# RWKV-style block: layer norm, WKV attention and Hadamard-rotated gated feed-forward

A Trainium2 kernel in raw Bass, and a series of changes to it. Each change is traced through the code, then its result is given.

The kernel walks 8192 tokens in 16 chunks of 512, with chunk 0 and the last chunk written out and the middle ones in a loop on TensorE, ScalarE and VectorE; the sync engine also writes out chunk 1, and GpSimd loops from chunk 2 to the last. Inside the chunks TensorE multiplies fp32 operands held as a float32r high part and a low part, with three products each, into four `banks` and four `acc` tiles. ScalarE makes the high parts, exponentials and evacuations; VectorE makes low parts, the normalisation and the `wkv` scans; GpSimd takes the inverse root, some butterflies and some low parts; the sync engine issues the DMAs. In chunk 0 the 64 weight units are split into `ring` and `resident`, and all but the four of `EARLY` are stored to `split_units`; later chunks stream 52 units through the four `ring` slots and keep 12 in `resident`. Semaphores order the engines, those of the chunk loop counting a fixed number per chunk, and `att`, `tmp`, `pab` and the late `resident` buffers reuse the bytes of `fly`.

## The inputs

The reference program's inputs, by name, type and shape:

~~~text
L0_attn_x: float32 [4, 2048, 512]
L0_attn_mu_r: float32 [512]
L0_attn_mu_k: float32 [512]
L0_attn_mu_v: float32 [512]
L0_attn_wkv_w: float32 [512]
L0_attn_wkv_u: float32 [512]
L0_attn_Wr: float32 [512, 512]
L0_attn_Wk: float32 [512, 512]
L0_attn_Wv: float32 [512, 512]
L0_attn_Wo: float32 [512, 512]
L0_ffn_W1: float32 [2048, 512]
L0_ffn_W2: float32 [512, 2048]
L0_ffn_W3: float32 [2048, 512]
~~~

## The kernel

This version passes the check below.

~~~python
from contextlib import ExitStack
import concourse.bass as bass
import numpy as np
from concourse import mybir
B, T, C, H = 4, 2048, 512, 2048
P = 128
N = 512
CHUNKS = B * T // N
CHUNKS_PER_ROW = T // N
KT = C // P
TT = N // P
FT = H // P
EPS = 1e-5
START = -1e38
LAG = 2
RING = 4
RAW = 4
MIX_AHEAD = 3
HID_SLOTS = 3
FLIP_AT = 12
def unit_order():
    order = [(q, kt) for q in ("k", "v", "r") for kt in range(KT)]
    for j in range(FT):
        order += [("w1", j), ("w3", j)]
        if j >= LAG:
            order.append(("w2", j - LAG))
        c, behind = divmod(j - 5, 4)
        if behind == 0 and c >= 0:
            order.append(("wo", c))
    return order + [("w2", FT - 2), ("wo", KT - 1), ("w2", FT - 1)]
UNITS = unit_order()
UNIT_AT = {u: n for n, u in enumerate(UNITS)}
NU = len(UNITS)
RESIDENT = [u for u in UNITS if u[0] != "w2"][1::4]
RESIDENT_AT = {u: n for n, u in enumerate(RESIDENT)}
EARLY = RESIDENT[:4]
STREAMED = [u for u in UNITS if u not in RESIDENT_AT]
STREAMED_AT = {u: n for n, u in enumerate(STREAMED)}
TURNS = len(STREAMED) // RING
assert len(STREAMED) % RING == 0
SPLIT_AHEAD = 4
BY_POOL = [u for u in UNITS[12:] if u[0] in ("w2", "w3")]
BY_DVE = [u for u in UNITS if u not in BY_POOL]
RAW_ORDER = [u for u in UNITS if u[0] != "w2"]
STORED = [u for u in UNITS if u not in EARLY]
POOL_COLUMNS, DVE_COLUMNS = slice(0, 304), slice(304, C)
def in_slot(units, slot):
    return [u for u in units if u not in EARLY and UNIT_AT[u] % RING == slot]
def split_in_step(j):
    return [u for u in units_of_step(j + 1) if UNIT_AT[u] >= 14]
def units_of_step(j):
    return [u for u in UNITS[12:] if (
        j == (u[1] if u[0] in ("w1", "w3") else min(u[1] + LAG, FT) if u[0] == "w2"
              else min(4 * u[1] + 5, FT)))]
def build(nc, x, w_units, vectors, hadamard, identity, out):
    f32, f32r = mybir.dt.float32, mybir.dt.float32r
    ALU, ACT = mybir.AluOpType, mybir.ActivationFunctionType
    split = nc.dram_tensor("split_units", [NU, P, 2 * C], f32, kind="Internal").ap()
    x_v = x.rearrange("(s t p) c -> s p t c", t=TT, p=P)
    out_v = out.rearrange("(s t p) c -> s p t c", t=TT, p=P)
    ctx = ExitStack()
    with ctx:
        def sb(name, shape, dt=f32, stack=ctx):
            return stack.enter_context(nc.sbuf_tensor(name, shape, dt))
        def sem(name):
            return ctx.enter_context(nc.semaphore(name))
        ident = sb("ident", [P, P])
        had = sb("had", [P, P])
        vec = sb("vec", [P, 5, KT])
        one_less_mu = sb("one_less_mu", [P, 3, KT])
        decay = sb("decay", [P, KT])
        exp_w = sb("exp_w", [P, KT])
        keep = sb("keep", [P, CHUNKS + 1])
        keep3 = sb("keep3", [P, 3 * (CHUNKS + 1)])
        reset3 = sb("reset3", [P, 3 * (CHUNKS + 1)])
        half = sb("half", [P, TT])
        carry = sb("carry", [P, KT, 3])
        carry_kept = sb("carry_kept", [P, 3])
        stats = sb("stats", [P, TT, 6])
        mean_var = sb("mean_var", [P, TT, 2])
        var_eps = sb("var_eps", [P, TT])
        rstd = sb("rstd", [P, TT])
        banks = [ctx.enter_context(nc.psum_tensor(f"bank{i}", [P, N], f32)) for i in range(4)]
        acc = [ctx.enter_context(nc.psum_tensor(f"acc{i}", [P, C], f32)) for i in range(TT)]
        xn = sb("xn", [P, TT, C])
        xt = sb("xt", [P, KT, N + 1])
        xs = sb("xs", [P, 2, KT, N], f32r)
        mixf = [sb(f"mixf{i}", [P, N]) for i in range(MIX_AHEAD)]
        mix = [sb(f"mix{i}", [P, 2, N], f32r) for i in range(MIX_AHEAD)]
        kvr = sb("kvr", [P, 3, KT, N])
        hidf = [sb(f"hidf{i}", [P, N]) for i in range(HID_SLOTS - 1)]
        hid = [sb(f"hid{i}", [P, 2, N], f32r) for i in range(HID_SLOTS)]
        raw = [sb(f"raw{i}", [P, C]) for i in range(RAW)]
        ring = [sb(f"ring{i}", [P, 2, C], f32r) for i in range(RING)]
        res = sb("res", [P, TT, C])
        resident = [sb(f"resident{i}", [P, 2, C], f32r) for i in range(len(EARLY))]
        with ExitStack() as early:
            fly = [sb(f"fly{i}", [P, FT, C], f32, early) for i in range(2)]
        att = [sb(f"att{i}", [P, 2, N], f32r) for i in range(2)]
        tmp = [sb(f"tmp{i}", [P, N]) for i in range(7)]
        pab = sb("pab", [P, 3, N + 1])
        hidf.append(sb(f"hidf{HID_SLOTS - 1}", [P, N]))
        resident += [sb(f"resident{i}", [P, 2, C], f32r) for i in range(len(EARLY), len(RESIDENT))]
        per = {}
        def counted(name, n):
            s = sem(name)
            per[s.name] = n
            return s
        ident_loaded = sem("ident_loaded")
        vec_loaded = sem("vec_loaded")
        had_loaded = sem("had_loaded")
        const_made = sem("const_made")
        decay_made = sem("decay_made")
        x0_loaded = [sem(f"x0_loaded{i}") for i in range(TT)]
        w2_loaded = [sem(f"w2_loaded{i}") for i in range(4)]
        raw_loaded = [sem(f"raw_loaded{i}") for i in range(RAW)]
        late_loaded = sem("late_loaded")
        unit_stored = [sem(f"unit_stored{i}") for i in range(RING)]
        x_loaded = counted("x_loaded", 16)
        res_loaded = counted("res_loaded", 16)
        out_stored = counted("out_stored", 16)
        slot_loaded = [counted(f"slot_loaded{i}", 16 * TURNS) for i in range(RING)]
        w2_psum = sem("w2_psum")
        w2_copied = sem("w2_copied")
        fly_dve = sem("fly_dve")
        fly_pool = sem("fly_pool")
        unit_hi = sem("unit_hi")
        lo_dve, lo_pool = sem("lo_dve"), sem("lo_pool")
        unit_done = counted("unit_done", NU)
        rkv_bank = counted("rkv_bank", 9)
        xt_psum = counted("xt_psum", KT)
        acc_tile = counted("acc_tile", TT - 1)
        kvr_ready = counted("kvr_ready", 12)
        mix_prev = counted("mix_prev", 12)
        mix_hi = counted("mix_hi", 12)
        xs_hi = counted("xs_hi", KT)
        xt_copied = counted("xt_copied", KT)
        wkv_exp = counted("wkv_exp", 16)
        gate_tanh = counted("gate_tanh", FT)
        hid_hi = counted("hid_hi", FT)
        att_hi = counted("att_hi", KT)
        mix_full = counted("mix_full", 12)
        mix_lo = counted("mix_lo", 12)
        xs_lo = counted("xs_lo", KT)
        exp_arg = counted("exp_arg", 16)
        hid_full = counted("hid_full", FT)
        hid_lo = counted("hid_lo", FT)
        att_full = counted("att_full", KT)
        att_lo = counted("att_lo", KT)
        out_ready = counted("out_ready", TT)
        var_ready = counted("var_ready", 1)
        xn_ready = counted("xn_ready", TT)
        shift_ready = counted("shift_ready", 1)
        vec_step = sem("vec_step")
        rstd_ready = counted("rstd_ready", 1)
        def wait(eng, s, t, k):
            value = t * per[s.name] + k
            if not isinstance(value, int) or value > 0:
                eng.wait_ge(s, value)
        def wait_unit(eng, t, unit):
            wait(eng, unit_done, t, UNIT_AT[unit] + 1)
        def wait_item(eng, t, n):
            wait(eng, unit_done, t, n + 1 if n >= 0 else n + 13 - NU)
        block = ctx.enter_context(nc.Block())
        def over_chunks(eng, chunk):
            chunk(0)
            with eng.Fori(1, CHUNKS - 1) as t:
                chunk(t)
            chunk(CHUNKS - 1)
        def is_last(t):
            return isinstance(t, int) and t == CHUNKS - 1
        def place(unit):
            return resident[RESIDENT_AT[unit]] if unit in EARLY else ring[UNIT_AT[unit] % RING]
        def source(unit):
            return fly[1][:, unit[1], :] if unit[0] == "w2" else raw[RAW_ORDER.index(unit) % RAW][:, :]
        def wait_split(eng, unit):
            if unit in BY_POOL:
                eng.wait_ge(lo_pool, BY_POOL.index(unit) + 1)
            else:
                eng.wait_ge(lo_dve, BY_DVE.index(unit) + 1)
        @block.sync
        def _(sp):
            def rows(a, t):
                return a[bass.ds(t * N, N), :].rearrange("(t p) c -> p t c", p=P)
            def load_x(t):
                wait(sp, xt_psum, t - 1, KT)
                sp.dma_start(xn[:, :, :], rows(x, t)).then_inc(x_loaded, 16)
            def load_residual(t):
                wait(sp, out_stored, t - 1, 16)
                sp.dma_start(res[:, :, :], rows(x, t)).then_inc(res_loaded, 16)
            def store(t):
                wait(sp, out_ready, t, TT)
                sp.dma_start(rows(out, t), res[:, :, :]).then_inc(out_stored, 16)
            def load_raw(m):
                if m >= RAW:
                    wait_split(sp, RAW_ORDER[m - RAW])
                name, i = RAW_ORDER[m]
                sp.dma_start(raw[m % RAW][:, :], w_units[name][i]).then_inc(raw_loaded[m % RAW], 16)
            def first_chunk():
                for n, unit in enumerate(UNITS):
                    wait_split(sp, unit)
                    if unit not in EARLY:
                        sp.dma_start(split[n].rearrange("p (a c) -> p a c", a=2),
                                     ring[n % RING][:, :, :].bitcast(f32)).then_inc(unit_stored[n % RING], 16)
                    if unit in RAW_ORDER and RAW_ORDER.index(unit) + RAW < len(RAW_ORDER):
                        load_raw(RAW_ORDER.index(unit) + RAW)
                    if unit == ("w1", 1):
                        load_x(1)
                    if unit == ("w1", 6):
                        load_residual(0)
            def chunk(t):
                second = isinstance(t, int) and t == 1
                for n, unit in enumerate(STREAMED):
                    if second and n < RING:
                        wait(sp, unit_done, 0, UNIT_AT[in_slot(UNITS, n)[-1]] + 1)
                    else:
                        wait(sp, unit_done, t, UNIT_AT[STREAMED[n - RING]] + 1 - (NU if n < RING else 0))
                    sp.dma_start(ring[n % RING][:, :, :].bitcast(f32),
                                 split[UNIT_AT[unit]].rearrange("p (a c) -> p a c", a=2))\
                        .then_inc(slot_loaded[n % RING], 16)
                    if second and n < len(RESIDENT) - len(EARLY):
                        late = RESIDENT[len(EARLY) + n]
                        sp.dma_start(resident[len(EARLY) + n][:, :, :].bitcast(f32),
                                     split[UNIT_AT[late]].rearrange("p (a c) -> p a c", a=2))\
                            .then_inc(late_loaded, 16)
                    if n == 4 and not is_last(t):
                        load_x(t + 1)
                    if n == 9:
                        store(t - 1)
                    if n == 20:
                        load_residual(t)
            sp.dma_start(ident[:, :], identity).then_inc(ident_loaded, 16)
            for tt in range(TT):
                sp.dma_start(xn[:, tt, :], x[tt * P:(tt + 1) * P, :]).then_inc(x0_loaded[tt], 16)
            sp.dma_start(had[:, :], hadamard).then_inc(had_loaded, 16)
            sp.dma_start(vec[:, :, :], vectors).then_inc(vec_loaded, 16)
            for i in range(4):
                sp.dma_start(fly[0][:, 4 * i:4 * i + 4, :],
                             w_units["w2"][4 * i:4 * i + 4].rearrange("j p c -> p j c")).then_inc(w2_loaded[i], 16)
            for m in range(RAW):
                load_raw(m)
            first_chunk()
            for i in range(RING):
                sp.wait_ge(unit_stored[i], 16 * len(in_slot(UNITS, i)))
            chunk(1)
            with sp.Fori(2, CHUNKS - 1) as t:
                chunk(t)
            chunk(CHUNKS - 1)
            store(CHUNKS - 1)
            wait(sp, out_stored, CHUNKS - 1, 16)
        def butterflies(eng, done, half_stage, cols):
            stage, difference = divmod(half_stage, 2)
            h = 2 ** stage
            view = "p (g two h) c -> p g two h c"
            src, dst = (fly[(stage + i) % 2][:, :, :].rearrange(view, two=2, h=h) for i in (1, 0))
            if not stage:
                eng.wait_ge(w2_copied, FT)
            elif not difference:
                eng.wait_ge(done, 2 * stage)
            for g in range(FT // (2 * h)):
                last = eng.tensor_tensor(dst[:, g, difference, :, cols], src[:, g, 0, :, cols],
                                         src[:, g, 1, :, cols], ALU.subtract if difference else ALU.add)
            last.then_inc(done, 1)
        @block.gpsimd
        def _(pool):
            def inverse_root(t):
                wait(pool, var_ready, t, 1)
                pool.tensor_tensor(rstd[:, :], var_eps[:, :], half[:, :], ALU.pow).then_inc(rstd_ready, 1)
            pool.wait_ge(const_made, 1)
            inverse_root(0)
            for i in range(8):
                butterflies(pool, fly_pool, i, POOL_COLUMNS)
            for i, unit in enumerate(BY_POOL):
                pool.wait_ge(unit_hi, UNIT_AT[unit] + 1)
                if unit == ("w2", 0):
                    pool.wait_ge(fly_dve, 8)
                    pool.wait_ge(fly_pool, 8)
                pool.tensor_tensor(place(unit)[:, 1, :], source(unit), place(unit)[:, 0, :].bitcast(f32),
                                   ALU.subtract).then_inc(lo_pool, 1)
                if unit == [u for u in split_in_step(TT + 2) if u in BY_POOL][-1]:
                    inverse_root(1)
            with pool.Fori(2, CHUNKS) as t:
                inverse_root(t)
        @block.tensor
        def _(pe):
            def weights(t, unit):
                if isinstance(t, int) and t == 0:
                    wait_split(pe, unit)
                    return place(unit)
                if unit in RESIDENT_AT:
                    if isinstance(t, int) and t == 1 and unit not in EARLY:
                        pe.wait_ge(late_loaded, 16 * (len(RESIDENT) - len(EARLY)))
                    return resident[RESIDENT_AT[unit]]
                n = STREAMED_AT[unit]
                wait(pe, slot_loaded[n % RING], t - 1, 16 * (n // RING + 1))
                return ring[n % RING]
            def transposes(t, kts, into):
                wait(pe, xn_ready, t, TT)
                for kt in kts:
                    for tt in range(TT):
                        last = pe.transpose(banks[into + kt % 2][:, tt * P:(tt + 1) * P],
                                            xn[:, tt, kt * P:(kt + 1) * P], ident[:, :])
                    last.then_inc(xt_psum, 1)
            def rkv_item(t, n):
                q, kt = divmod(n, KT)
                w = weights(t, UNITS[n])
                m_in = mix[n % MIX_AHEAD]
                wait(pe, mix_hi, t, n + 1)
                wait(pe, mix_lo, t, n + 1)
                for m in range(KT):
                    if kt == 0:
                        if q == 0 and m % 2 == 0:
                            wait(pe, hid_full, t - 1, FT - 1 + m // 2)
                        elif q:
                            wait(pe, kvr_ready, t, KT * (q - 1) + m + 1)
                    col = slice(m * P, (m + 1) * P)
                    pe.matmul(banks[m][:, :], w[:, 0, col], m_in[:, 0, :], start=kt == 0, stop=False)
                    pe.matmul(banks[m][:, :], w[:, 1, col], m_in[:, 0, :], start=False, stop=False)
                    last = pe.matmul(banks[m][:, :], w[:, 0, col], m_in[:, 1, :], start=False,
                                     stop=kt == KT - 1)
                    if m == KT - 1:
                        last.then_inc(unit_done, 1)
                    elif kt == KT - 1:
                        last.then_inc(rkv_bank, 1)
            def up(t, j):
                b = 2 * (j % 2)
                if j == 0:
                    wait(pe, kvr_ready, t, 10)
                    wait(pe, xs_hi, t, KT)
                    wait(pe, xs_lo, t, KT)
                elif j == 1:
                    wait(pe, kvr_ready, t, 12)
                else:
                    wait(pe, hid_full, t, j - 1)
                if j in (FLIP_AT + 1, FLIP_AT + 2) and not is_last(t):
                    wait(pe, xt_copied, t + 1, 2 * (j - FLIP_AT))
                for n, name in enumerate(("w1", "w3")):
                    w = weights(t, (name, j))
                    for kt in range(KT):
                        col = slice(kt * P, (kt + 1) * P)
                        pe.matmul(banks[b + n][:, :], w[:, 0, col], xs[:, 0, kt, :], start=kt == 0, stop=False)
                        pe.matmul(banks[b + n][:, :], w[:, 1, col], xs[:, 0, kt, :], start=False, stop=False)
                        last = pe.matmul(banks[b + n][:, :], w[:, 0, col], xs[:, 1, kt, :], start=False,
                                         stop=kt == KT - 1)
                    last.then_inc(unit_done, 1)
            def down(t, unit, a, first=False, final=False):
                w = weights(t, unit)
                for tt in range(TT):
                    col = slice(tt * P, (tt + 1) * P)
                    if first:
                        wait(pe, out_ready, t - 1, tt + 1)
                    pe.matmul(acc[tt][:, :], a[:, 0, col], w[:, 0, :], start=first, stop=False)
                    pe.matmul(acc[tt][:, :], a[:, 1, col], w[:, 0, :], start=False, stop=False)
                    last = pe.matmul(acc[tt][:, :], a[:, 0, col], w[:, 1, :], start=False, stop=final)
                    if tt == TT - 1:
                        last.then_inc(unit_done, 1)
                    elif final:
                        last.then_inc(acc_tile, 1)
            def ffn_down(t, j):
                wait(pe, hid_hi, t, j + 1)
                wait(pe, hid_lo, t, j + 1)
                down(t, ("w2", j), hid[j % HID_SLOTS], first=j == 0, final=j == FT - 1)
            def att_down(t, c):
                wait(pe, att_hi, t, c + 1)
                wait(pe, att_lo, t, c + 1)
                down(t, ("wo", c), att[c % 2])
            def chunk(t):
                for n in range(12):
                    rkv_item(t, n)
                for j in range(FT):
                    up(t, j)
                    if j in (FLIP_AT, FLIP_AT + 1) and not is_last(t):
                        wait(pe, hid_full, t, j)
                        transposes(t + 1, (0, 1) if j == FLIP_AT else (2, 3), 2 - 2 * (j % 2))
                    if j >= LAG:
                        ffn_down(t, j - LAG)
                    if j >= 5 and j % 4 == 1:
                        att_down(t, (j - 5) // 4)
                ffn_down(t, FT - 2)
                att_down(t, KT - 1)
                ffn_down(t, FT - 1)
            pe.wait_ge(ident_loaded, 16)
            transposes(0, (0, 1), 2)
            transposes(0, (2, 3), 0)
            pe.wait_ge(had_loaded, 16)
            for j in range(FT):
                pe.wait_ge(w2_loaded[j // 4], 16)
                if j >= TT:
                    pe.wait_ge(w2_copied, j + 1 - TT)
                pe.matmul(acc[j % TT][:, :], had[:, :], fly[0][:, j, :], start=True, stop=True).then_inc(w2_psum, 1)
            over_chunks(pe, chunk)
        @block.scalar
        def _(act):
            def mix_first(t, n):
                q, kt = divmod(n, KT)
                if n == 0:
                    wait(act, xt_copied, t, KT)
                    wait(act, shift_ready, t, 1)
                wait(act, mix_lo, t, n + 1 - MIX_AHEAD)
                act.activation(mixf[n % MIX_AHEAD][:, :], xt[:, kt, 0:N], ACT.Copy,
                               scale=one_less_mu[:, q, kt:kt + 1]).then_inc(mix_prev, 1)
            def mix_second(t, n):
                wait(act, mix_full, t, n + 1)
                wait_item(act, t, n - MIX_AHEAD)
                act.activation(mix[n % MIX_AHEAD][:, 0, :], mixf[n % MIX_AHEAD][:, :],
                               ACT.Copy).then_inc(mix_hi, 1)
            def evacuate(t, q):
                for m in range(KT):
                    if m < KT - 1:
                        wait(act, rkv_bank, t, 3 * q + m + 1)
                    else:
                        wait_item(act, t, 4 * q + 3)
                    if q == 0 and m == 0:
                        wait(act, att_full, t - 1, KT)
                    act.activation(kvr[:, q, m, :], banks[m][:, :], ACT.Tanh if q == 2 else ACT.Copy,
                                   scale=0.5 if q == 2 else 1.0).then_inc(kvr_ready, 1)
            def copy_xt(t, kts, bank):
                wait(act, shift_ready, t, 1)
                for kt in kts:
                    wait(act, xt_psum, t, kt + 1)
                    act.activation(xt[:, kt, 1:N + 1], banks[bank + kt % 2][:, :],
                                   ACT.Copy).then_inc(xt_copied, 1)
            def split_hi(unit):
                n = UNIT_AT[unit]
                if unit[0] == "w2":
                    act.wait_ge(fly_dve, 8)
                    act.wait_ge(fly_pool, 8)
                else:
                    m = RAW_ORDER.index(unit)
                    act.wait_ge(raw_loaded[m % RAW], 16 * (m // RAW + 1))
                before = in_slot(UNITS[:n], n % RING)
                if unit not in EARLY and before:
                    act.wait_ge(unit_done, UNIT_AT[before[-1]] + 1)
                    act.wait_ge(unit_stored[n % RING], 16 * len(before))
                act.activation(place(unit)[:, 0, :], source(unit), ACT.Copy,
                               scale=0.5 if unit[0] == "wo" else 1.0).then_inc(unit_hi, 1)
            def exponentials(t, c):
                for i, a in enumerate((0, 1, 4, 5)):
                    wait(act, exp_arg, t, 4 * c + i + 1)
                    act.activation(tmp[a][:, :], tmp[a][:, :], ACT.Exp).then_inc(wkv_exp, 1)
            def chunk(t):
                first = isinstance(t, int) and t == 0
                wait(act, unit_done, t, UNIT_AT[("w3", FT - 1)] + 1 - NU)
                for kt in range(KT):
                    act.activation(xs[:, 0, kt, :], xt[:, kt, 1:N + 1], ACT.Copy).then_inc(xs_hi, 1)
                mix_first(t, MIX_AHEAD)
                for n in range(12):
                    if n % KT == KT - 1:
                        evacuate(t, n // KT)
                    if n + MIX_AHEAD < 12:
                        mix_second(t, n + MIX_AHEAD)
                    if n + MIX_AHEAD + 1 < 12:
                        mix_first(t, n + MIX_AHEAD + 1)
                    if first and n < 10:
                        split_hi(UNITS[n + SPLIT_AHEAD])
                exponentials(t, 0)
                for j in range(FT):
                    f = hidf[j % HID_SLOTS]
                    wait_unit(act, t, ("w1", j))
                    wait(act, hid_lo, t, j + 1 - HID_SLOTS)
                    act.activation(f[:, :], banks[2 * (j % 2)][:, :], ACT.Tanh, scale=0.5)\
                        .then_inc(gate_tanh, 1)
                    if j in (FLIP_AT, FLIP_AT + 1) and not is_last(t):
                        copy_xt(t + 1, (0, 1) if j == FLIP_AT else (2, 3), 2 - 2 * (j % 2))
                    wait(act, hid_full, t, j + 1)
                    wait(act, unit_done, t, UNIT_AT[("w2", (j - HID_SLOTS) % FT)] + 1
                         - (NU if j < HID_SLOTS else 0))
                    act.activation(hid[j % HID_SLOTS][:, 0, :], f[:, :], ACT.Copy).then_inc(hid_hi, 1)
                    if first:
                        for unit in split_in_step(j):
                            split_hi(unit)
                    c, stage = divmod(j + 1, 4)
                    if stage == 0 and c < KT:
                        exponentials(t, c)
                    if stage == 3:
                        wait(act, att_full, t, c + 1)
                        wait(act, unit_done, t, UNIT_AT[("wo", (c - 2) % KT)] + 1 - (NU if c < 2 else 0))
                        act.activation(att[c % 2][:, 0, :], tmp[6][:, :], ACT.Copy).then_inc(att_hi, 1)
                if not is_last(t):
                    mix_first(t + 1, 0)
                    for n in range(MIX_AHEAD):
                        if n + 1 < MIX_AHEAD:
                            mix_first(t + 1, n + 1)
                        mix_second(t + 1, n)
            act.wait_ge(vec_loaded, 16)
            act.activation(exp_w[:, :], vec[:, 3, :], ACT.Exp).then_inc(decay_made, 1)
            act.wait_ge(decay_made, 1)
            act.activation(decay[:, :], exp_w[:, :], ACT.Copy, scale=-1.0).then_inc(decay_made, 1)
            act.wait_ge(const_made, 2)
            copy_xt(0, (0, 1), 2)
            copy_xt(0, (2, 3), 0)
            mix_first(0, 0)
            for n in range(MIX_AHEAD):
                if n + 1 < MIX_AHEAD:
                    mix_first(0, n + 1)
                mix_second(0, n)
            for j in range(FT):
                act.wait_ge(w2_psum, j + 1)
                act.activation(fly[1][:, j, :], acc[j % TT][:, :], ACT.Copy,
                               scale=0.5 / float(np.sqrt(H))).then_inc(w2_copied, 1)
            for unit in UNITS[:SPLIT_AHEAD]:
                split_hi(unit)
            over_chunks(act, chunk)
        @block.vector
        def _(dve):
            steps = [0, 0]
            def step(ins):
                steps[0] += 1
                ins.then_inc(vec_step, 1)
                return steps[0]
            def wait_step(base, k):
                dve.wait_ge(vec_step, base + k)
            def token_stats(t, tt):
                if isinstance(t, int) and t == 0:
                    dve.wait_ge(x0_loaded[tt], 16)
                elif tt == 0:
                    wait(dve, x_loaded, t - 1, 16)
                return step(dve.bn_stats(stats[:, tt, :], xn[:, tt, :]))
            def token_mean_var(tt):
                return step(dve.bn_aggr(mean_var[:, tt, :], stats[:, tt, :]))
            def add_eps(base, ready):
                wait_step(base, ready)
                dve.tensor_scalar(var_eps[:, :], mean_var[:, :, 1], EPS, None, ALU.add).then_inc(var_ready, 1)
            def normalise(t, tt):
                wait(dve, rstd_ready, t, 1)
                dve.tensor_scalar(xn[:, tt, :], xn[:, tt, :], mean_var[:, tt, 0:1], rstd[:, tt:tt + 1],
                                  ALU.subtract, ALU.mult).then_inc(xn_ready, 1)
            def mix_item(t, n):
                q, kt = divmod(n, KT)
                f = mixf[n % MIX_AHEAD]
                wait(dve, mix_prev, t, n + 1)
                dve.scalar_tensor_tensor(f[:, :], xt[:, kt, 1:N + 1], vec[:, q, kt:kt + 1], f[:, :],
                                         ALU.mult, ALU.add).then_inc(mix_full, 1)
            def mix_rest(t, n):
                f, m = mixf[n % MIX_AHEAD], mix[n % MIX_AHEAD]
                wait(dve, mix_hi, t, n + 1)
                dve.tensor_tensor(m[:, 1, :], f[:, :], m[:, 0, :].bitcast(f32), ALU.subtract)\
                    .then_inc(mix_lo, 1)
            def mix_items(t, first, end):
                mix_item(t, first)
                for n in range(first + 1, end):
                    mix_item(t, n)
                    mix_rest(t, n - 1)
                mix_rest(t, end - 1)
            def shift(t):
                dve.tensor_scalar(xt[:, :, 0:1], xt[:, :, N:N + 1],
                                  keep[:, bass.ds(t, 1)], None, ALU.mult).then_inc(shift_ready, 1)
            def wkv(t, base, c, stage, at):
                k, v, th = (kvr[:, q, c, :] for q in range(3))
                before = [pab[:, i, 0:N] for i in range(3)]
                after = [pab[:, i, 1:N + 1] for i in range(3)]
                w, u = decay[:, c:c + 1], vec[:, 4, c:c + 1]
                if stage == 0:
                    if c == 0:
                        wait(dve, kvr_ready, t, 12)
                    step(dve.tensor_copy(pab[:, :, 0], carry[:, c, :]))
                    top = step(dve.tensor_tensor_scan(after[0], w.to_broadcast([P, N]), k,
                                                      carry[:, c, 0:1], ALU.add, ALU.max))
                    wait_step(base, top)
                    dve.scalar_tensor_tensor(tmp[0][:, :], before[0], w, after[0], ALU.add,
                                             ALU.subtract).then_inc(exp_arg, 1)
                    peak = step(dve.scalar_tensor_tensor(tmp[3][:, :], k, u, before[0], ALU.add, ALU.max))
                    dve.tensor_tensor(tmp[1][:, :], k, after[0], ALU.subtract).then_inc(exp_arg, 1)
                    wait_step(base, peak)
                    dve.tensor_tensor(tmp[4][:, :], before[0], tmp[3][:, :], ALU.subtract).then_inc(exp_arg, 1)
                    dve.scalar_tensor_tensor(tmp[5][:, :], k, u, tmp[3][:, :], ALU.add,
                                             ALU.subtract).then_inc(exp_arg, 1)
                elif stage == 1:
                    wait(dve, wkv_exp, t, 4 * c + 4)
                    ev = step(dve.tensor_tensor(tmp[2][:, :], tmp[1][:, :], v, ALU.mult))
                    at["den"] = step(dve.tensor_tensor_scan(after[2], tmp[0][:, :], tmp[1][:, :],
                                                            carry[:, c, 2:3], ALU.mult, ALU.add))
                    wait_step(base, ev)
                    at["num"] = step(dve.tensor_tensor_scan(after[1], tmp[0][:, :], tmp[2][:, :],
                                                            carry[:, c, 1:2], ALU.mult, ALU.add))
                    at["ev"] = step(dve.tensor_tensor(tmp[3][:, :], tmp[5][:, :], v, ALU.mult))
                elif stage == 2:
                    wait_step(base, at["ev"])
                    d = step(dve.tensor_tensor(tmp[2][:, :], tmp[4][:, :], before[2], ALU.mult))
                    n = step(dve.tensor_tensor(tmp[6][:, :], tmp[4][:, :], before[1], ALU.mult))
                    wait_step(base, d)
                    at["d"] = step(dve.tensor_tensor(tmp[2][:, :], tmp[2][:, :], tmp[5][:, :], ALU.add))
                    wait_step(base, n)
                    at["n"] = step(dve.tensor_tensor(tmp[6][:, :], tmp[6][:, :], tmp[3][:, :], ALU.add))
                else:
                    wait_step(base, at["n"])
                    r = step(dve.reciprocal(tmp[2][:, :], tmp[2][:, :]))
                    kept = step(dve.tensor_tensor(carry_kept[:, :], pab[:, :, N],
                                                  keep3[:, bass.ds(t * 3 + 3, 3)], ALU.mult))
                    wait_step(base, r)
                    y = step(dve.tensor_tensor(tmp[6][:, :], tmp[6][:, :], tmp[2][:, :], ALU.mult))
                    wait_step(base, kept)
                    step(dve.tensor_tensor(carry[:, c, :], carry_kept[:, :],
                                           reset3[:, bass.ds(t * 3 + 3, 3)], ALU.add))
                    wait_step(base, y)
                    dve.scalar_tensor_tensor(tmp[6][:, :], th, 1.0, tmp[6][:, :], ALU.add,
                                             ALU.mult).then_inc(att_full, 1)
            def att_rest(t, c):
                wait(dve, att_hi, t, c + 1)
                dve.tensor_tensor(att[c % 2][:, 1, :], tmp[6][:, :], att[c % 2][:, 0, :].bitcast(f32),
                                  ALU.subtract).then_inc(att_lo, 1)
            def split_lo(unit):
                if unit in BY_POOL:
                    return
                dve.wait_ge(unit_hi, UNIT_AT[unit] + 1)
                dve.scalar_tensor_tensor(place(unit)[:, 1, :], source(unit), 0.5 if unit[0] == "wo" else 1.0,
                                         place(unit)[:, 0, :].bitcast(f32), ALU.mult,
                                         ALU.subtract).then_inc(lo_dve, 1)
            def chunk(t):
                steps[0] = 0
                first = isinstance(t, int) and t == 0
                base = t * STEPS + steps[1]
                at = {}
                if not first:
                    wait_step(base, 0)
                mix_item(t, MIX_AHEAD)
                for n in range(MIX_AHEAD, 12):
                    if n + 1 < 12:
                        mix_item(t, n + 1)
                    mix_rest(t, n)
                    if n == 7:
                        for kt in range(KT):
                            wait(dve, xs_hi, t, kt + 1)
                            dve.tensor_tensor(xs[:, 1, kt, :], xt[:, kt, 1:N + 1],
                                              xs[:, 0, kt, :].bitcast(f32), ALU.subtract).then_inc(xs_lo, 1)
                    if first:
                        split_lo(UNITS[n + SPLIT_AHEAD - MIX_AHEAD])
                        if n >= 4:
                            butterflies(dve, fly_dve, n - 4, DVE_COLUMNS)
                if first:
                    split_lo(UNITS[13])
                    dve.wait_ge(fly_pool, 8)
                    dve.wait_ge(fly_dve, 8)
                wkv(t, base, 0, 0, at)
                for j in range(FT):
                    f, h, b = hidf[j % HID_SLOTS], hid[j % HID_SLOTS], 2 * (j % 2)
                    wait(dve, gate_tanh, t, j + 1)
                    g = step(dve.scalar_tensor_tensor(f[:, :], f[:, :], 1.0, banks[b][:, :], ALU.add, ALU.mult))
                    wait_unit(dve, t, ("w3", j))
                    wait_step(base, g)
                    dve.tensor_tensor(f[:, :], f[:, :], banks[b + 1][:, :], ALU.mult).then_inc(hid_full, 1)
                    if first:
                        for unit in split_in_step(j):
                            split_lo(unit)
                    c, stage = divmod(j + 1, 4)
                    if stage == 0:
                        att_rest(t, c - 1)
                    if c < KT:
                        wkv(t, base, c, stage, at)
                    if not is_last(t):
                        if 1 < j <= TT + 1:
                            at["mean_var"] = token_mean_var(j - 2)
                        if 1 <= j <= TT:
                            token_stats(t + 1, j - 1)
                        if j == TT + 2:
                            add_eps(base, at["mean_var"])
                        if TT + 3 <= j < 2 * TT + 3:
                            normalise(t + 1, j - TT - 3)
                        if j == 2 * TT + 3:
                            shift(t + 1)
                    wait(dve, hid_hi, t, j + 1)
                    dve.tensor_tensor(h[:, 1, :], f[:, :], h[:, 0, :].bitcast(f32), ALU.subtract)\
                        .then_inc(hid_lo, 1)
                if not is_last(t):
                    mix_items(t + 1, 0, MIX_AHEAD)
                wait(dve, res_loaded, t, 16)
                for tt in range(TT):
                    if tt < TT - 1:
                        wait(dve, acc_tile, t, tt + 1)
                    else:
                        wait(dve, unit_done, t, NU)
                    dve.tensor_tensor(res[:, tt, :], res[:, tt, :], acc[tt][:, :], ALU.add)\
                        .then_inc(out_ready, 1)
                if not is_last(t):
                    assert steps[0] == STEPS, steps
            dve.memset(half[:, :], -0.5).then_inc(const_made, 1)
            for table, value in ((keep, 1.0), (keep3, 1.0), (reset3, 0.0), (carry, 0.0)):
                at0 = step(dve.memset(table[:], value))
            wait_step(0, at0)
            rows = CHUNKS_PER_ROW
            step(dve.memset(keep[:, 0:CHUNKS + 1:rows], 0.0))
            step(dve.memset(keep3[:, :].rearrange("p (s a) -> p s a", a=3)[:, 0:CHUNKS + 1:rows, :], 0.0))
            step(dve.memset(reset3[:, :].rearrange("p (s a) -> p s a", a=3)[:, 0:CHUNKS + 1:rows, 0], START))
            step(dve.memset(carry[:, :, 0], START))
            dve.wait_ge(vec_loaded, 16)
            dve.tensor_scalar(one_less_mu[:, :, :], vec[:, 0:3, :], -1.0, 1.0, ALU.mult, ALU.add)\
                .then_inc(const_made, 1)
            dve.wait_ge(decay_made, 2)
            for tt in range(TT):
                wait_step(0, token_stats(0, tt))
                done = token_mean_var(tt)
            add_eps(0, done)
            for tt in range(TT):
                normalise(0, tt)
            dve.memset(xt[:, :, 0], 0.0).then_inc(shift_ready, 1)
            steps[1] = steps[0]
            mix_items(0, 0, MIX_AHEAD)
            for unit in UNITS[:SPLIT_AHEAD]:
                split_lo(unit)
            over_chunks(dve, chunk)
STEPS = 15 * KT + FT + 2 * TT
def _square_units(w):
    return np.ascontiguousarray(w.T).reshape(KT, P, C)
def _up_units(w):
    return np.ascontiguousarray(w.reshape(FT, P, KT, P).transpose(0, 3, 2, 1)).reshape(FT, P, KT * P)
def kernel(L0_attn_x, L0_attn_mu_r, L0_attn_mu_k, L0_attn_mu_v, L0_attn_wkv_w, L0_attn_wkv_u,
           L0_attn_Wr, L0_attn_Wk, L0_attn_Wv, L0_attn_Wo, L0_ffn_W1, L0_ffn_W2, L0_ffn_W3):
    import concourse.bacc as bacc
    from concourse.bass_utils import run_bass_kernel_spmd
    weights = {
        "k": _square_units(np.asarray(L0_attn_Wk)), "v": _square_units(np.asarray(L0_attn_Wv)),
        "r": _square_units(np.asarray(L0_attn_Wr)), "wo": _square_units(np.asarray(L0_attn_Wo)),
        "w1": _up_units(np.asarray(L0_ffn_W1)), "w3": _up_units(np.asarray(L0_ffn_W3)),
        "w2": np.ascontiguousarray(np.asarray(L0_ffn_W2).T).reshape(FT, P, C),
    }
    vectors = np.stack([np.asarray(v).reshape(KT, P).T for v in
                        (L0_attn_mu_k, L0_attn_mu_v, L0_attn_mu_r, L0_attn_wkv_w, L0_attn_wkv_u)], axis=1)
    hadamard = np.ones((1, 1), np.float32)
    while len(hadamard) < P:
        hadamard = np.block([[hadamard, hadamard], [hadamard, -hadamard]])
    arrays = {
        "x": np.ascontiguousarray(np.asarray(L0_attn_x).reshape(B * T, C)),
        "vectors": np.ascontiguousarray(vectors),
        "hadamard": np.ascontiguousarray(hadamard, np.float32),
        "identity": np.eye(P, dtype=np.float32),
    } | {f"units_{n}": w for n, w in weights.items()}
    nc = bacc.Bacc("TRN2", target_bir_lowering=False, num_devices=1)
    ap = {n: nc.dram_tensor(n, a.shape, mybir.dt.from_np(a.dtype), kind="ExternalInput").ap()
          for n, a in arrays.items()}
    out = nc.dram_tensor("out", (B * T, C), mybir.dt.float32, kind="ExternalOutput").ap()
    build(nc, ap["x"], {n: ap[f"units_{n}"] for n in weights}, ap["vectors"], ap["hadamard"],
          ap["identity"], out)
    r = run_bass_kernel_spmd(nc, [arrays], core_ids=[0])
    return r.results[0]["out"].reshape(B, T, C)
~~~

## The check

Each version is built for the chip and then run in the instruction-level simulator with its race detector on. The run must end, and the outputs must be finite and agree with the reference within bounds. A version can fail by a data race (a PSUM bank conflict among them), a semaphore race, a deadlock, NaN or inf, wrong values, a read of memory that it has not written, or a refusal by the build. The simulator fills memory that was never written with NaN and refuses most reads of bytes that still belong to an earlier tile.

## Change 1, to the kernel above

~~~diff
--- before.py
+++ after.py
@@ -432,8 +432,7 @@
                 if unit not in EARLY and before:
                     act.wait_ge(unit_done, UNIT_AT[before[-1]] + 1)
                     act.wait_ge(unit_stored[n % RING], 16 * len(before))
-                act.activation(place(unit)[:, 0, :], source(unit), ACT.Copy,
-                               scale=0.5 if unit[0] == "wo" else 1.0).then_inc(unit_hi, 1)
+                act.activation(place(unit)[:, 0, :], source(unit), ACT.Copy).then_inc(unit_hi, 1)
             def exponentials(t, c):
                 for i, a in enumerate((0, 1, 4, 5)):
                     wait(act, exp_arg, t, 4 * c + i + 1)
~~~

`split_hi` now copies the high part of every unit unscaled, dropping the factor 0.5 for `wo`, while `split_lo` is unchanged. Two things are to be checked: whether the two halves of `place(unit)` for `wo` still sum to half the weight, and whether the three products in `down`, which omit low times low, give the attention output within bounds for those halves.

`BY_POOL` holds only `w2` and `w3`, so VectorE makes the low part of `wo`. Its high part h is now the weight w written as float32r. `split_lo` forms 0.5 * w - h, so the low part l lies near -0.5 * w and is no longer a small residue. Still h + l is 0.5 * w, short only of the rounding of l. All other units had scale 1.0 in both lines, so the half is kept.

With A and a the high and low parts of `att`, `down` adds A*h, a*h and A*l, which is (A + a)(h + l) - a*l. Here a is what one float32r write left of `tmp[6]`, and l has the size of the wanted factor. The missing a*l is therefore one rounding step of the wanted product, and the rounding of l adds one more. Even if float32r kept only the eight significant bits of bf16, each would be at most 2^-8 of the product, together under one percent. The attention output keeps its factor and loses only precision.

Verdict: it passes the check.

Result: the version passed the check.

## Change 2, on top of change 1

~~~diff
--- before.py
+++ after.py
@@ -39,11 +39,10 @@
 TURNS = len(STREAMED) // RING
 assert len(STREAMED) % RING == 0
 SPLIT_AHEAD = 4
-BY_POOL = [u for u in UNITS[12:] if u[0] in ("w2", "w3")]
-BY_DVE = [u for u in UNITS if u not in BY_POOL]
+BY_DVE, BY_POOL = UNITS[:14], UNITS[14:]
 RAW_ORDER = [u for u in UNITS if u[0] != "w2"]
 STORED = [u for u in UNITS if u not in EARLY]
-POOL_COLUMNS, DVE_COLUMNS = slice(0, 304), slice(304, C)
+POOL_COLUMNS, DVE_COLUMNS = slice(0, 288), slice(288, C)
 def in_slot(units, slot):
     return [u for u in units if u not in EARLY and UNIT_AT[u] % RING == slot]
 def split_in_step(j):
@@ -587,7 +586,8 @@
                     kept = step(dve.tensor_tensor(carry_kept[:, :], pab[:, :, N],
                                                   keep3[:, bass.ds(t * 3 + 3, 3)], ALU.mult))
                     wait_step(base, r)
-                    y = step(dve.tensor_tensor(tmp[6][:, :], tmp[6][:, :], tmp[2][:, :], ALU.mult))
+                    y = step(dve.scalar_tensor_tensor(tmp[6][:, :], tmp[6][:, :], 0.5, tmp[2][:, :],
+                                                      ALU.mult, ALU.mult))
                     wait_step(base, kept)
                     step(dve.tensor_tensor(carry[:, c, :], carry_kept[:, :],
                                            reset3[:, bass.ds(t * 3 + 3, 3)], ALU.add))
@@ -599,12 +599,9 @@
                 dve.tensor_tensor(att[c % 2][:, 1, :], tmp[6][:, :], att[c % 2][:, 0, :].bitcast(f32),
                                   ALU.subtract).then_inc(att_lo, 1)
             def split_lo(unit):
-                if unit in BY_POOL:
-                    return
                 dve.wait_ge(unit_hi, UNIT_AT[unit] + 1)
-                dve.scalar_tensor_tensor(place(unit)[:, 1, :], source(unit), 0.5 if unit[0] == "wo" else 1.0,
-                                         place(unit)[:, 0, :].bitcast(f32), ALU.mult,
-                                         ALU.subtract).then_inc(lo_dve, 1)
+                dve.tensor_tensor(place(unit)[:, 1, :], source(unit), place(unit)[:, 0, :].bitcast(f32),
+                                  ALU.subtract).then_inc(lo_dve, 1)
             def chunk(t):
                 steps[0] = 0
                 first = isinstance(t, int) and t == 0
@@ -617,7 +614,7 @@
                     if n + 1 < 12:
                         mix_item(t, n + 1)
                     mix_rest(t, n)
-                    if n == 7:
+                    if n == 10:
                         for kt in range(KT):
                             wait(dve, xs_hi, t, kt + 1)
                             dve.tensor_tensor(xs[:, 1, kt, :], xt[:, kt, 1:N + 1],
@@ -638,9 +635,6 @@
                     wait_unit(dve, t, ("w3", j))
                     wait_step(base, g)
                     dve.tensor_tensor(f[:, :], f[:, :], banks[b + 1][:, :], ALU.mult).then_inc(hid_full, 1)
-                    if first:
-                        for unit in split_in_step(j):
-                            split_lo(unit)
                     c, stage = divmod(j + 1, 4)
                     if stage == 0:
                         att_rest(t, c - 1)
~~~

GpSimd takes the low parts of all units from 14 on, the 0.5 for `wo` moves into `wkv`, the butterfly columns divide at 288, and the `xs` low parts move to `n == 10`. Two things are to be checked: whether 0.5 reaches the attention output exactly once, and whether GpSimd's `unit_hi` and `var_ready` waits are all met without needing its own later low parts.

In the version it starts from, `split_hi` copies `wo` unscaled. The `wo` units are 28, 41, 54 and 62, all in `UNITS[14:]`, so GpSimd writes source minus high part and the halves sum to the whole weight. `y` multiplies by 0.5 and the reciprocal, and the last line of `wkv` multiplies by `th` + 1, with `th` the tanh of half the receptance. That is one sigmoid, so 0.5 enters once.

ScalarE raises `unit_hi` in the order of `UNITS`. It splits the units of step j + 1 during step j, which needs only products of step j or below, and `split_hi` waits for slot users at least four units earlier. `inverse_root(1)` stands after unit 34, the last of `split_in_step(6)`. VectorE reaches `add_eps` at `j == 6`, having needed `unit_done` at 31, so low parts through unit 30; its `load_x(1)` follows unit 14. No wait points forward.

VectorE now makes units 0 to 13, since `split_lo(UNITS[13])` no longer returns early, and that matches `BY_DVE`. The columns meet at 288, and `n == 10` precedes the use in `up`.

Verdict: it passes the check.

Result: the version passed the check.

## Change 3, on top of change 2

~~~diff
--- before.py
+++ after.py
@@ -210,10 +210,9 @@
             def chunk(t):
                 second = isinstance(t, int) and t == 1
                 for n, unit in enumerate(STREAMED):
-                    if second and n < RING:
-                        wait(sp, unit_done, 0, UNIT_AT[in_slot(UNITS, n)[-1]] + 1)
-                    else:
-                        wait(sp, unit_done, t, UNIT_AT[STREAMED[n - RING]] + 1 - (NU if n < RING else 0))
+                    before = UNIT_AT[STREAMED[n - RING]] + 1 if n >= RING else (
+                        0 if second else UNIT_AT[STREAMED[n - RING]] + 1 - NU)
+                    wait(sp, unit_done, t, before)
                     sp.dma_start(ring[n % RING][:, :, :].bitcast(f32),
                                  split[UNIT_AT[unit]].rearrange("p (a c) -> p a c", a=2))\
                         .then_inc(slot_loaded[n % RING], 16)
~~~

Chunk 1's first `RING` reloads of `ring` now wait until `unit_done` equals `NU`, rather than for the slot's last unit in chunk 0. Two things are to be checked: whether `unit_done` reaches `NU` without any DMA that the sync engine issues after that wait, and whether the reloads and late `resident` loads follow all accesses to the `ring` and `fly` bytes they overwrite.

For `t` at 1 and `n < RING` the wait is for 1 * 64 + 0. Chunk 0 gives 12 + 32 + 20 = 64 increments, each behind a `wait_split` on `lo_dve` up to 14 or `lo_pool` up to 50. Besides the set-up loads of `ident`, `had`, `vec` and the first `xn`, the DMAs these need are the 48 raw loads, all of the 60 stores but the last in each slot, the four `w2` loads and `load_x(1)`, from which VectorE makes the `var_ready` that GpSimd awaits after unit 34. All are issued before `chunk(1)`, and the weights come from `place(unit)`, so 64 is reached.

TensorE has finished with `ring` at 64, since each unit's last matmul is counted. The stores are waited for at 256, 192, 256 and 256, and all their data has then been read. For `fly`, the last accesses are the `w2` splits: `wait_split` on `("w2", 15)` needs `lo_pool` at 50, and that low part follows `unit_hi` at 64. GpSimd passed `fly_dve` and `fly_pool` at 8 before `("w2", 0)`, so the butterflies are over too. The eight late loads follow these waits in the sync engine's stream, and `att`, `tmp` and `pab` lie on other bytes.

Verdict: it passes the check.

Result: the version passed the check.

## Change 4, to the kernel above

~~~diff
--- before.py
+++ after.py
@@ -588,7 +588,8 @@
                     kept = step(dve.tensor_tensor(carry_kept[:, :], pab[:, :, N],
                                                   keep3[:, bass.ds(t * 3 + 3, 3)], ALU.mult))
                     wait_step(base, r)
-                    y = step(dve.tensor_tensor(tmp[6][:, :], tmp[6][:, :], tmp[2][:, :], ALU.mult))
+                    y = step(dve.scalar_tensor_tensor(tmp[6][:, :], tmp[6][:, :], 0.5, tmp[2][:, :],
+                                                      ALU.mult, ALU.mult))
                     wait_step(base, kept)
                     step(dve.tensor_tensor(carry[:, c, :], carry_kept[:, :],
                                            reset3[:, bass.ds(t * 3 + 3, 3)], ALU.add))
~~~

The product `y` in the last stage of `wkv` becomes a `scalar_tensor_tensor` that also multiplies by 0.5. Two things are to be checked: whether the factors in `wkv`, `split_hi` and `split_lo` together apply one half exactly once to the attention output, and whether the new instruction keeps the `vec_step` count and the waits on `r` and `y` that order `tmp[6]` and `tmp[2]`.

`wo` is not in `BY_POOL`, so both halves take the scale: `split_hi` copies with `scale=0.5 if unit[0] == "wo" else 1.0`, and `split_lo` subtracts that high part from 0.5 times the source. They sum to half the weight. `evacuate` makes `th` the tanh of half the receptance, and the last line of `wkv` multiplies `tmp[6]` by `th` + 1, which is twice the sigmoid. Twice the sigmoid times half the weight already gives factor 1 when `tmp[6]` holds numerator over denominator. The new line stores half of that quotient, so `down` adds 2 * 0.5 * 0.5 = 0.5 of the attention term.

The new instruction is still wrapped in `step`, so `STEPS` stays at 84. `wait_step(base, r)` stands before it and `wait_step(base, y)` after it, so `tmp[6]` and `tmp[2]` are ordered, and `carry` comes from `pab`, untouched by the factor.

`res` thus gets x, the full feed-forward term and half the attention in all 16 chunks. A lost half is no rounding, and the values are wrong.

Verdict: it gives wrong values.

Result: the version gave wrong values.

~~~text
output 0 (4, 2048, 512): relative error 1.188e-01 (under 2e-2 is asked for); farthest at (1, 0, 346): 0.7427316904067993 for -0.10533201694488525
~~~

## Change 5, on top of change 2

~~~diff
--- before.py
+++ after.py
@@ -614,7 +614,7 @@
                     if n + 1 < 12:
                         mix_item(t, n + 1)
                     mix_rest(t, n)
-                    if n == 10:
+                    if n == 7:
                         for kt in range(KT):
                             wait(dve, xs_hi, t, kt + 1)
                             dve.tensor_tensor(xs[:, 1, kt, :], xt[:, kt, 1:N + 1],
@@ -635,6 +635,9 @@
                     wait_unit(dve, t, ("w3", j))
                     wait_step(base, g)
                     dve.tensor_tensor(f[:, :], f[:, :], banks[b + 1][:, :], ALU.mult).then_inc(hid_full, 1)
+                    if first:
+                        for unit in split_in_step(j):
+                            split_lo(unit)
                     c, stage = divmod(j + 1, 4)
                     if stage == 0:
                         att_rest(t, c - 1)
~~~

The `xs` low parts return to `n == 7`, and the vector engine again calls `split_lo` for the units of `split_in_step(j)` in chunk 0. Two things are to be checked: whether each `place(unit)[:, 1, :]` is written by one engine only, and whether `wait_split` covers every access to `raw`, `fly[1]` and `ring` before those bytes are read or reused.

In the version it starts from, `BY_POOL` is `UNITS[14:]`, and GpSimd's loop writes `place(unit)[:, 1, :]` for all 50 of them; `split_lo` writes whatever unit it is given. At `j` = 0, `split_in_step(0)` holds `("w1", 1)`, unit 14. Both engines wait for `unit_hi` at 15, read `raw[2]` and write the low half of `ring[2]`. ScalarE raises `unit_hi` to 15 after `wait(act, hid_full, t, j + 1)`, which puts GpSimd behind VectorE's `hid_full` product. VectorE's very next instruction is its low part, reported by `lo_dve`, while GpSimd waits only on `unit_hi`. Two unordered writes meet in `ring[2]`.

`wait_split` sends units from 14 on to `lo_pool`. The store of `ring[2]`, TensorE's read and `load_raw(18)` into `raw[2]` can therefore overlap VectorE's access as well. Those need `lo_pool` at 1, which GpSimd's own write supplies, so the clash of writes is met first.

Both engines form the same difference, so the double write alone spares the value; a reload of `raw[2]` under VectorE's read would not. The race detector stops at the double write.

Verdict: it fails with a data race.

Result: the version failed with a data race.

~~~text
RaceCondition: Single-core race (core 0)
WRITE(ring2) without proper synchronization with prior op WRITE(ring2) which is DVE instruction #106, but this WRITE is only synchronized with DVE instructions through #105.
Prior Instruction I-5339 : DVE TensorTensor wait:S[unit_hi]>=15 out=[dt.float32r@ring2_set+512:[[1024, 128], [1, 512]]] in=[dt.float32@raw2_set:[[512, 128], [1, 512]], dt.float32@ring2_set:[[1024, 128], [1, 512]]] op=AluOpType.subtract  update:S[lo_dve]++1
Current Instruction I-811 :  PL TensorTensor wait:S[unit_hi]>=15 out=[dt.float32r@ring2_set+512:[[1024, 128], [1, 512]]] in=[dt.float32@raw2_set:[[512, 128], [1, 512]], dt.float32@ring2_set:[[1024, 128], [1, 512]]] op=AluOpType.subtract  update:S[lo_pool]++1
~~~
